# A change to a kernel

A Trainium2 kernel in raw Bass. Each change is traced through the code before it is run; then its result is given, and at the end why.

## The inputs

From the reference program:

~~~python
kernel_name = 'mk_prb_d2_jaxref_r8_999e2d'
~~~

The reference program's inputs, by name, type and shape:

~~~text
L0_attn_x: float32 [4, 512, 128]
L0_attn_Wq: float32 [128, 128]
L0_attn_Wk: float32 [128, 128]
L0_attn_Wv: float32 [128, 128]
L0_attn_Wo: float32 [128, 128]
L0_attn_bo: float32 [128]
L0_ffn_w_gate: int32 [384, 128]
L0_ffn_w_up: int32 [384, 128]
L0_ffn_w_down: int32 [128, 384]
L1_attn_w_qkv: float32 [3072, 128]
L1_attn_w_out: float32 [128, 1024]
L1_attn_b_out: float32 [128]
L1_ffn_g1: float32 [128]
L1_ffn_g2: float32 [128]
L1_ffn_w_down: float32 [128, 64]
L1_ffn_wq: float32 [64, 64]
L1_ffn_wk: float32 [64, 64]
L1_ffn_wv: float32 [64, 64]
L1_ffn_w_up: float32 [64, 128]
L1_ffn_router_w: float32 [128, 8]
L1_ffn_w1: float32 [8, 128, 256]
L1_ffn_w2: float32 [8, 256, 128]
L1_ffn_w3: float32 [8, 128, 256]
~~~

## The kernel

This version passes the check below. Parts that the changes do not touch are left out, as marked.

~~~python
from contextlib import ExitStack
import concourse.bass as bass
from concourse import mybir
import numpy as np
F32 = mybir.dt.float32
BF16 = mybir.dt.bfloat16
I32 = mybir.dt.int32
U32 = mybir.dt.uint32
ALU = mybir.AluOpType
ACT = mybir.ActivationFunctionType
AX = mybir.AxisListType
P = 128
BATCH, N, D = 4, 512, 128
T = N // P
H = 16
# ... lines 16 to 22 left out
LN_EPS, RMS_EPS, H_EPS = 1e-5, 1e-5, 1e-8
W_SCALE = 1.0 / 127.0
NEG = -1e30
R, C = 2, H // 2
G, GH = 4, 4
SLOT = 64
MROW = 48
Q_PARTS = (0, 1, 2, 0, 1, 0)
K_PARTS = (0, 0, 0, 1, 1, 2)
XT = T + 2
UNITS = G * XT // 2
SOFT = GH * T
P_RING = 6
L0_AT = 5
OT_AT = 6
# ... lines 38 to 61 stand in the diff
    order = []
# ... lines 63 to 72 stand in the diff
        return [("hidden", e, fc, k) for k in range(2)]
    def output(e, tiles=range(T)):
        return [("output", e, t) for t in tiles]
    def both(e):
        return hidden(e, 0) + output(e - 1, (0, 1)) + hidden(e, 1) + output(e - 1, (2, 3))
    places = {
        "start": hidden(0, 0) + hidden(0, 1),
        "gate": hidden(1, 0) + output(0) + hidden(1, 1),
# ... lines 81 to 87 stand in the diff
        "out0": hidden(6, 0) + output(5, (0, 1)), "norm1": hidden(6, 1) + output(5, (2, 3)),
        "xn1T": hidden(7, 0) + output(6, (0, 1)), "square": hidden(7, 1) + output(6, (2, 3)),
        "hT": output(7),
    })
    return places
BESIDE = beside_places()
EXPERT_ORDER = [item for items in BESIDE.values() for item in items]
def product_plan():
    plans = {}
    state = {}
    def begin(section):
        state.update(plan={}, uses=[0] * PLACES, signals=[0] * PLACES, order=[])
        plans[section] = (state["plan"], state["uses"], state["signals"])
    def use(place, *key, signalled=True):
        order = state["order"]
        since = order[len(order) - order[::-1].index(place):] if place in order else order
        shared = {o: state["uses"][o] for o in sharing(place) if o in since or place not in order}
        state["uses"][place] += 1
        state["signals"][place] += signalled
        order.append(place)
        state["plan"][key] = (place, state["uses"][place], state["signals"][place], shared)
    def expert(kind, e, *piece):
        if kind == "hidden" and piece[1] == 0:
            use(1 + piece[0] if e < MAX_FROM else 2, "ehid", e, piece[0])
        if kind == "output" and piece[0] == 0:
            use(BANK + 6 + e % 2, "ey", e)
    def beside(on, place):
        for item in BESIDE.get(place, []) if on else []:
# ... lines 116 to 138 stand in the diff
        elif piece[0] == 0:
            use(BANK + HOUT_BANK, "hout")
    def junction(b, n):
# ... lines 142 to 148 stand in the diff
            use(BANK + 4, "up1")
        if n:
            use(BANK + 3, "v0")
            use(3, "rope", 1)
        if b:
            use(BANK + 5, "tT")
            use(BANK + 4, "logit")
    def head(on):
        beside(on, "start")
        beside(on, "gate")
# ... lines 159 to 169 stand in the diff
        use(BANK + 1, "xn1T")
        beside(on, "xn1T")
        beside(on, "square")
        use(BANK + 3, "hT")
        beside(on, "hT")
        use(BANK + 0, "c")
        use(1, "rope", 2)
        use(BANK + 1, "v1")
    def rest():
        for key in projections(0):
            use(3, *key)
        for u in range(UNITS + 2):
            if u < UNITS:
                use(0, "hs", u)
                early, late = maxima_at(u)
                for n in early:
                    maxima(1, n)
            if u >= 2 and (u - 2) % 3 == 0:
                use(2, "hy", (u - 2) // 3, signalled=False)
            if u < UNITS:
                for kind, key in in_turn(pieces_at(u), late):
                    if kind == "piece":
                        use(3, *key)
                    else:
                        maxima(1, key)
# ... lines 195 to 208 left out
PLANS = product_plan()
# ... lines 210 to 222 left out
RINGS = {"hqk", "hv"}
def ring_before(plan):
    reader = {"hqk": "act", "hv": "act"}
    last, found = {}, {}
    for key, (pair, *_) in plan.items():
        before = last.get(pair)
# ... lines 229 to 232 left out
def build(nc, dram, out):
    ctx = ExitStack()
    with ctx:
        def sb(name, shape, dt=F32):
            return ctx.enter_context(nc.sbuf_tensor(name, shape, dt))
        psum = ctx.enter_context(nc.psum_tensor("psum", [P, 8, N], F32))
# ... lines 239 to 265 left out
        qs = sb("qs", [P, H, N], BF16)
        ks = sb("ks", [P, C, N], BF16)
        maxima = sb("maxima", [P, 2, SOFT])
        m_hi = sb("m_hi", [SOFT, 2, P], BF16)
        m_lo = sb("m_lo", [SOFT, 2, P], BF16)
        probs = sb("probs", [P, P_RING, N])
        v_aug = sb("v_aug", [P, T, H, 32])
# ... lines 273 to 275 left out
        aoT = sb("aoT", [P, N])
        cT = sb("cT", [64, N])
        coarse = sb("coarse", [P, 3, 2 * P])
        qT = [sb("qT", [P, 2, XT * P])]
        kT = [sb("kT", [P, 2, XT * P])]
        v_h = sb("v_h", [P, 2, XT, GH * HDH])
# ... lines 282 to 285 left out
        a_sum = sb("a_sum", [P, XT, H])
        a_rc = sb("a_rc", [P, 2, T, H])
# ... lines 288 to 290 left out
        silu = (aoT[:, :], o_sb[:, :])
# ... lines 292 to 307 left out
        setup_dve = sem("setup_dve")
        in_first = sem("in_first")
        in_rest = sem("in_rest")
# ... lines 311 to 328 left out
        m_hi_done = sem("m_hi_done", 2 * G)
        m_in = [sem(f"m_in{g}", 2 * M_DMAS * 16) for g in range(G)]
        pv_done = sem("pv_done", 2 * G * SOFT, prime=True)
        orc_done = sem("orc_done", 2 * G, prime=True)
# ... lines 333 to 336 left out
        hmax_done = sem("hmax_done", UNITS)
        hsub_done = sem("hsub_done", UNITS)
        hexp_done = sem("hexp_done", UNITS)
        hsum_done = sem("hsum_done", UNITS)
        habd_done = sem("habd_done", UNITS)
        hpv_done = sem("hpv_done", UNITS, prime=True)
# ... lines 343 to 347 left out
        def nth(s, b, k):
            assert k + s[2] > 0
# ... lines 350 to 353 left out
        def drain(b, *key):
            place, use, _, _ = PLANS[b.section][0][key]
            return drained[place][0], b.plan_count(1, place, use + 1)
        def room(b, *key):
            place, use, _, shared = PLANS[b.section][0][key]
            held = 2 if key[0] in RINGS and use > 1 and LAST_KIND[b.section][key] else 1
            return [(place, use - held)] + list(shared.items())
        def ends(b, *key):
            return filled[PLANS[b.section][0][key][0]][0], 1
        def frees(b, *key):
            return drained[PLANS[b.section][0][key][0]][0], 1
        def bank(b, *key):
            place, use, _, _ = PLANS[b.section][0][key]
            if place >= BANK:
                return place - BANK
            return 2 * place + (use % 2 if key[0] in RINGS else 0)
# ... lines 370 to 392 left out
        def _(sp):
            x_v = dram["x"].rearrange("b (t p) d -> b p t d", p=P)
            out_v = out.rearrange("b (t p) d -> b p t d", p=P)
            def stack(b, a):
                hd = (HD0, HD1)[a]
                rows = hd * C
                for r in range(R):
                    to = qs[SLOT * r + MROW:SLOT * r + MROW + 2, C * r:C * (r + 1), :]
                    sp.dma_start(to, zeros[0:2 * C, :]).then_inc(stack_in[a][0], 16)
                    if a == 1:
                        used = 6 * HD1
                        for p0 in range(used, MROW, 16):
                            n = min(16, MROW - p0)
                            sp.dma_start(ks[SLOT * r + p0:SLOT * r + p0 + n, :, :], zeros[0:n * C, :])\
                                .then_inc(stack_in[a][0], 16)
                for side, (dst, order) in enumerate(((qs, Q_PARTS), (ks, K_PARTS))):
                    sp.wait_ge(*nth(lo_done, b, side + 1 if a == 0 else 3))
                    for s, part in enumerate(order):
                        for r in range(R):
                            p0 = SLOT * r + hd * s
                            if side == 0:
                                to = qs[p0:p0 + hd, C * r:C * (r + 1), :]
                            else:
                                to = ks[p0:p0 + hd, :, :]
                            src = parts[rows * r:rows * (r + 1), side, part, :] if a == 0 else \
                                parts[64 * side + rows * r:64 * side + rows * (r + 1), 0, part, :]
                            sp.dma_start(to, src).then_inc(stack_in[a][0], 16)
            def maxima_rows(b, a, g):
                sp.wait_ge(*drain(b, "mT", a, g))
                c0 = g * GH // R
                for src, row in ((m_hi, MROW), (m_lo, MROW + 1)):
                    for r in range(R):
                        k = SOFT // R
                        to = qs[SLOT * r + row:SLOT * r + row + 1, C * r + c0:C * r + c0 + GH // R, :]
                        sp.dma_start(to, src[k * r:k * (r + 1), g % 2, :]).then_inc(m_in[g][0], 16)
# ... lines 428 to 430 left out
            def stacks(b, a):
                sp.wait_ge(*nth(pv_done, b, a * MAXIMA))
                stack(b, a)
            def rows(b, a):
                for g in range(G):
# ... lines 436 to 452 left out
            sp.wait_ge(setup_dve[0], SETUP_DVE)
# ... lines 454 to 457 left out
        def _(pool):
# ... lines 459 to 461 left out
            pool.memset(coarse[:, :, 2 * P - BLOCK:2 * P], 0.0).then_inc(setup_pool[0], 1)
            pool.memset(hidden[:, :, :], 0.0).then_inc(setup_pool[0], 1)
            pool.wait_ge(setup_pool[0], 5)
            for k, sign in enumerate((-1, 1)):
                pool.affine_select(out=hidden[:, k, :], in_=hidden[:, k, :], compare_op=ALU.is_ge, fill=NEG,
# ... lines 467 to 473 stand in the diff
                pool.tensor_tensor(rstd[i][:, :], var_eps[i][:, :], w["neg_half"][:, :], ALU.pow)\
                    .then_inc(done[0], 1)
            def norm0(b):
                pool.wait_ge(*nth(stats0_done, b, 2 * T))
                inverse_root(b, 0, rstd0_done, 0, mv[0][:, :, 1], 0)
                pool.wait_ge(*nth(xn_done, b, T))
                pool.tensor_tensor(x_sb[:, :, :], x_sb[:, :, :],
                                   w["bo"][:, :].unsqueeze(1).to_broadcast([P, T, D]), ALU.add)\
                    .then_inc(xb_done[0], 1)
            def head(b, moe):
                pool.wait_ge(*nth(stats1_done, b, 2 * T))
# ... lines 485 to 490 stand in the diff
                for level in range(1, LEVELS + 1):
                    pair = src.rearrange("p (n two) -> p n two", two=2)
                    if level > 1:
                        pool.wait_ge(*nth(coarse_done, b, level - 1))
                    pool.tensor_tensor(sums[:, at:at + width], pair[:, :, 0], pair[:, :, 1], ALU.add)\
# ... lines 496 to 498 left out
                at, to = 0, 0
                for level in range(1, LEVELS + 1):
# ... lines 501 to 503 left out
                    for kind, (odd, power) in enumerate(((1, level), (0, level), (0, 0))):
                        scale = w["halves"][:, power:power + 1].unsqueeze(2)\
                            .to_broadcast([P, half // BLOCK, BLOCK])
                        pool.tensor_tensor(
                            coarse[:, kind, to:to + half].rearrange("p (k i) -> p k i", i=BLOCK),
                            halves[:, :, odd, :], scale, ALU.mult).then_inc(coarse_done[0], 1)
                    at, to = at + width, to + half
            def rest(b, after):
                pool.wait_ge(*nth(xn1_done, b, T))
                pool.wait_ge(*nth(out_done, b, 0))
                pool.tensor_tensor(x1[:, :, :], x_sb[:, :, :],
                                   w["b_out"][:, :].unsqueeze(1).to_broadcast([P, T, D]), ALU.add)\
                    .then_inc(base_done[0], 1)
                for u in range(UNITS):
# ... lines 518 to 523 left out
            def junction(b, after):
# ... lines 525 to 530 left out
                pool.wait_ge(*drain(b, "hout"))
                pool.tensor_tensor(x1[:, :, :], x1[:, :, :], x2[:, :, :], ALU.add).then_inc(acc_done[0], 1)
            batches(pool, rest, junction, head, lambda b: None)
        def take_y(act, b, g):
            act.wait_ge(*nth(hpv_done, b, 3 * (g + 1)))
            for cc in range(2):
                ins = act.activation(wide[:, 2 * g + cc, :], psum[:, bank(b, "hy", g) + cc, :], ACT.Copy)
            ins.then_inc(*frees(b, "hy", g))
        @block.scalar
        def _(act):
# ... lines 541 to 543 left out
            for name in REST:
                act.dma_start(w[name][:], dram[name]).then_inc(in_rest[0], 16)
            act.wait_ge(in_first[0], 16 * len(FIRST))
            act.wait_ge(setup_pool[0], SETUP_POOL)
            def split(b, k, src, side):
# ... lines 549 to 553 left out
                act.activation(parts[:, side, 0, :], src, ACT.Copy).then_inc(hi_done[0], 1)
            def split_rest(b, k, src, side):
                act.wait_ge(*nth(rem_done, b, k + 1))
                act.activation(parts[:, side, 1, :], src, ACT.Copy).then_inc(mid_done[0], 1)
            def attention(b, a):
                for g in range(G):
                    for i in range(SOFT):
                        n = (a * G + g) * SOFT + i
                        width = N - (i % T) * P
                        act.wait_ge(*fill(b, "st", a, g, i))
                        act.wait_ge(*nth(pv_done, b, max(n - P_RING + 1, 0)))
                        act.activation(probs[:, n % P_RING, 0:width], psum[:, bank(b, "st", a, g, i), 0:width],
                                       ACT.Exp, scale=(1.0 / HD0, 1.0 / HD1 ** 0.5)[a])\
                            .then_inc(*frees(b, "st", a, g, i))
                        if i == LAG and g:
                            output(b, a, g - 1)
                output(b, a, G - 1)
            def take_ao(b, a):
                act.wait_ge(*fill(b, "aoT", a))
                act.activation(aoT[:, :], psum[:, bank(b, "aoT", a), :], ACT.Copy).then_inc(*frees(b, "aoT", a))
            def output(b, a, g):
                act.wait_ge(*nth(pv_done, b, (a * G + g + 1) * SOFT))
                if g:
                    act.wait_ge(*fill(b, "o", a, g - 1))
                act.activation(o_sb[:, :], psum[:, bank(b, "oT", a, g), :], ACT.Copy).then_inc(*frees(b, "oT", a, g))
            def expert(b, kind, e, *piece):
# ... lines 580 to 587 left out
                act.activation(esilu[fc], psum[:, bank(b, "ehid", e, fc), :], ACT.Silu)\
                    .then_inc(esilu_done[0], 1)
            def junction(b, after):
                if after:
                    act.wait_ge(*fill(after, "xnT"))
                    act.activation(xnT[:, :], psum[:, bank(after, "xnT"), :], ACT.Copy)\
                        .then_inc(*frees(after, "xnT"))
                if b:
                    take_ao(b, 1)
                if after:
                    act.wait_ge(*fill(after, "v0"))
                    act.activation(v_aug[:, :, :, 0:HD0],
                                   psum[:, bank(after, "v0"), :].rearrange("p (t h d) -> p t h d", t=T, h=H),
                                   ACT.Copy).then_inc(*frees(after, "v0"))
                    split(after, 0, rot[:, 0, :], 0)
                if b:
                    act.wait_ge(*fill(b, "tT"))
                    act.activation(hT[:, :], psum[:, bank(b, "tT"), :], ACT.Copy, scale=w["g2"][:, 0:1])\
                        .then_inc(*frees(b, "tT"))
# ... lines 607 to 613 left out
            def head(b, moe):
                beside(moe, "start", expert)
                beside(moe, "gate", expert)
                for f in range(FC0):
                    act.wait_ge(*fill(b, "ffn", f))
                    if f >= 2:
                        act.wait_ge(*drain(b, "ffn", f - 2))
# ... lines 621 to 627 stand in the diff
                beside(moe, "out0", expert)
                beside(moe, "norm1", expert)
                act.wait_ge(*fill(b, "xn1T"))
                act.activation(xn1T[:, :], psum[:, bank(b, "xn1T"), :], ACT.Copy).then_inc(*frees(b, "xn1T"))
                beside(moe, "xn1T", expert)
                beside(moe, "square", expert)
                act.wait_ge(in_rest[0], 16 * len(REST))
                act.wait_ge(*fill(b, "hT"))
                act.activation(h1T[:, :], psum[:, bank(b, "hT"), :], ACT.Copy, scale=w["g1"][:, 0:1])\
                    .then_inc(*frees(b, "hT"))
                beside(moe, "hT", expert)
                act.wait_ge(*fill(b, "c"))
                act.activation(cT[:, :], psum[0:64, bank(b, "c"), :], ACT.Copy).then_inc(*frees(b, "c"))
# ... lines 641 to 643 left out
                act.activation(v_aug[:, :, :, 0:HD1],
                               psum[:, bank(b, "v1"), 0:T * 64].rearrange("p (t h d) -> p t h d", t=T, h=H),
                               ACT.Copy).then_inc(*frees(b, "v1"))
            def rest(b, after):
                def take(key):
# ... lines 649 to 654 left out
                    if key[0] == "hqk":
                        _, _, cc, side, ext = key
                        n0, n = (0, N) if ext == 0 else (N, 2 * P)
                        act.activation((qT, kT)[side][g % 2][:, cc, n0:n0 + n], psum[:, bank(b, *key), 0:n],
                                       ACT.Copy).then_inc(*frees(b, *key))
                        return
                    tp = key[2]
                    if tp == 0 and g >= 2:
                        act.wait_ge(*nth(hpv_done, b, 3 * (g - 1)))
                    act.activation(v_h[:, g % 2, 2 * tp:2 * tp + 2, :],
                                   psum[:, bank(b, *key), :].rearrange("p (t n) -> p t n", t=2),
                                   ACT.Copy).then_inc(*frees(b, *key))
                for key in projections(0):
                    take(key)
                for u in range(UNITS + 2):
                    if u < UNITS:
# ... lines 671 to 694 left out
        def router_start(dve, b):
            link, steps = chain(dve, b, 0)
            dve.wait_ge(*fill(b, "logit"))
            dve.tensor_copy(logit[:, :, :], psum[:, bank(b, "logit"), 0:T * EXPERTS].rearrange(
                "p (t e) -> p t e", t=T)).then_inc(*frees(b, "logit"))
# ... lines 700 to 704 left out
            assert steps[0] == ROUTE_SUB
        def router_end(dve, b):
# ... lines 707 to 714 left out
            link(dve.tensor_tensor(route[:, 2, :, :], route[:, 2, :, :], route[:, 3, :, :], ALU.add))
            dve.wait_ge(*nth(route_exp, b, 1))
            link(dve.tensor_reduce(route_s[:, 0, :], route[:, 1, :, :], AX.X, ALU.add))
# ... lines 718 to 720 left out
            link(dve.tensor_reduce(route_s[:, 2, :], route[:, 4, :, :], AX.X, ALU.add))
            link(dve.reciprocal(route_s[:, 3, :], route_s[:, 2, :]))
            link(dve.tensor_tensor(route[:, 5, :, :], route[:, 4, :, :], wide_of(route_s[:, 3, :]), ALU.mult))
            assert steps[0] == ROUTE_STEPS, steps[0]
        def add_expert(dve, b, e):
# ... lines 726 to 730 left out
            for t in range(T):
                ins = dve.scalar_tensor_tensor(out=x1[:, t, :], in0=psum[:, bank(b, "ey", e), t * P:(t + 1) * P],
                                               scalar=route[:, 5, t, e:e + 1], in1=x1[:, t, :],
                                               op0=ALU.mult, op1=ALU.add)
            ins.then_inc(*frees(b, "ey", e))
# ... lines 736 to 747 stand in the diff
                dve.tensor_copy(w_f[name][:, :], w_int[name]).then_inc(setup_dve[0], 1)
            dve.wait_ge(setup_pool[0], SETUP_POOL)
            def norm_stats(b, k, src):
                done = (stats0_done, stats1_done)[k]
                for t in range(T):
# ... lines 753 to 767 left out
            def square_sums(b, k, src):
                apart(dve, 2 + k)
                for t in range(T):
                    dve.tensor_tensor_reduce(ao[:, t, :], src[:, t, :], src[:, t, :], 1.0 / D, 0.0,
                                             ALU.mult, ALU.add, rms[:, t:t + 1]).then_inc(ss_done[0], 1)
# ... lines 773 to 777 left out
            def rotate(b, k, i, table, side):
                key = ("rope", k)
                dve.wait_ge(*fill(b, *key))
                dve.tensor_tensor(rot[:, i, :], psum[:, bank(b, *key), :], w[table][:, 0, :], ALU.mult)\
                    .then_inc(rot_a[0], 1)
                dve.tensor_tensor(rot[:, i + 1, :], psum[:, bank(b, *key) + 1, :], w[table][:, 1, :], ALU.mult)\
                    .then_inc(*frees(b, *key))
                dve.wait_ge(*drain(b, *key))
                dve.tensor_tensor(rot[:, i, :], rot[:, i, :], rot[:, i + 1, :], ALU.add).then_inc(rot_done[0], 1)
            def split(b, k, i, side):
                dve.wait_ge(*nth(hi_done, b, k + 1))
                dve.tensor_tensor(rot[:, i, :], rot[:, i, :], parts[:, side, 0, :], ALU.subtract)\
                    .then_inc(rem_done[0], 1)
                dve.wait_ge(*nth(mid_done, b, k + 1))
                dve.tensor_tensor(parts[:, side, 2, :], rot[:, i, :], parts[:, side, 1, :], ALU.subtract)\
                    .then_inc(lo_done[0], 1)
            def row_maxima(b, a, g, i):
                t = i % T
                width = (t + 1) * P
                s = psum[:, bank(b, "smax", a, g, i), 0:width]
                dve.wait_ge(*fill(b, "smax", a, g, i))
                dve.tensor_reduce(maxima[:, g % 2, i:i + 1], s, AX.X, ALU.max)\
                    .then_inc(*frees(b, "smax", a, g, i))
            def negate_maxima(b, a, g):
                src = psum[0:SOFT, bank(b, "mT", a, g), 0:P]
                dve.wait_ge(*fill(b, "mT", a, g))
                if g >= 2:
                    dve.wait_ge(*nth(m_in[g - 2], b, M_DMAS * 16 * (a + 1)))
                dve.tensor_scalar(m_hi[:, g % 2, :], src, -1.0, None, ALU.mult).then_inc(m_hi_done[0], 1)
                dve.wait_ge(*nth(m_hi_done, b, a * G + g + 1))
                dve.scalar_tensor_tensor(out=m_lo[:, g % 2, :], in0=src, scalar=-1.0, in1=m_hi[:, g % 2, :],
                                         op0=ALU.mult, op1=ALU.subtract).then_inc(*frees(b, "mT", a, g))
            def normalise(b, a, g):
                hd = (HD0, HD1)[a]
                o = psum[:, bank(b, "o", a, g), :].rearrange("p (t j d) -> p t j d", t=T, j=GH)
                dve.wait_ge(*fill(b, "o", a, g))
                dve.reciprocal(o_rc[:, g % 2, :, :], o[:, :, :, HD0]).then_inc(orc_done[0], 1)
                dve.wait_ge(*nth(orc_done, b, a * G + g + 1))
                dve.tensor_tensor(
                    ao[:, :, 0:H * hd].rearrange("p t (h d) -> p t h d", d=hd)[:, :, g * GH:(g + 1) * GH, :],
                    o[:, :, :, 0:hd], o_rc[:, g % 2, :, :].unsqueeze(3).to_broadcast([P, T, GH, hd]), ALU.mult)\
                    .then_inc(*frees(b, "o", a, g))
            def maxima_step(b, a, n):
                g, i = divmod(n, SOFT)
# ... lines 822 to 832 stand in the diff
                        stats0(after)
                    if after and n == NORM0_AT + 8:
                        norm0(after)
                    if a == 1 and n in ENDINGS:
                        ending(b, *ENDINGS[n])
                normalise(b, a, G - 1)
            def widen(b, t):
                dve.tensor_copy(rc_wide[:, t % 2, :, :],
                                a_rc[:, 1, t, :].unsqueeze(2).to_broadcast([P, H, HDH]))\
                    .then_inc(wide_rc[0], 1)
# ... lines 843 to 850 stand in the diff
                    widen(b, 0)
                    widen(b, 1)
                elif kind == "spread":
                    t, half = piece
                    y = wide[:, 4 * half:4 * half + 4, t * P:(t + 1) * P]
                    if t == 0 and half == 0:
                        dve.wait_ge(*drain(b, "hy", G - 1))
                    dve.wait_ge(*fill(b, "spread", t, half))
                    dve.tensor_tensor(y, psum[:, bank(b, "spread", t, half), :].rearrange("p (c n) -> p c n", c=4),
                                      y, ALU.mult).then_inc(*frees(b, "spread", t, half))
                    if half == 1 and t + 2 < T:
                        widen(b, t + 2)
                elif piece[0] == T - 1:
                    dve.wait_ge(*nth(base_done, b, 1))
                    dve.wait_ge(*fill(b, "hout"))
                    dve.tensor_tensor(x1[:, :, :], psum[:, bank(b, "hout"), :].rearrange("p (t d) -> p t d", t=T),
                                      x1[:, :, :], ALU.add).then_inc(*frees(b, "hout"))
            def expert(b, kind, e, *piece):
# ... lines 869 to 876 left out
                dve.tensor_tensor(wide[:, 2 * (e % 2) + fc, :], psum[:, bank(b, "ehid", e, fc) + 1, :],
                                  esilu[fc], ALU.mult).then_inc(*frees(b, "ehid", e, fc))
            def junction(b, after):
# ... lines 880 to 882 left out
                if b:
                    dve.wait_ge(*fill(b, "up1"))
                    dve.tensor_tensor(x2[:, :, :], psum[:, bank(b, "up1"), :].rearrange("p (t d) -> p t d", t=T),
                                      xn1[:, :, :], ALU.add).then_inc(*frees(b, "up1"))
# ... lines 887 to 898 left out
            def head(b, moe):
                beside(moe, "start", expert)
                if moe:
                    router_end(dve, moe)
                beside(moe, "gate", expert)
                for f in range(FC0):
                    dve.wait_ge(*nth(silu_done, b, f + 1))
                    dve.scalar_tensor_tensor(out=wide[:, L0_AT + f, :], in0=psum[:, bank(b, "ffn", f) + 1, :],
# ... lines 907 to 913 stand in the diff
                dve.wait_ge(*nth(xb_done, b, 1))
                dve.wait_ge(*fill(b, "out0"))
                dve.tensor_tensor(x_sb[:, :, :], psum[:, bank(b, "out0"), :].rearrange("p (t d) -> p t d", t=T),
                                  x_sb[:, :, :], ALU.add).then_inc(*frees(b, "out0"))
                dve.wait_ge(*drain(b, "out0"))
# ... lines 919 to 931 left out
            def rest(b, after):
                def extract(u):
                    kind = 0 if u % 3 < 2 else 1
                    pair = psum[:, bank(b, "hs", u):bank(b, "hs", u) + 2, :].rearrange("p k (h n) -> p (k h) n", n=P)
# ... lines 936 to 938 left out
                    for q in range(4):
                        rows = slice(32 * q, 32 * q + 32)
                        ins = dve.tensor_tensor(
                            s32[rows, u % 2, :, :], pair[rows, :, rows],
                            w["band"][rows, kind, :].unsqueeze(1).to_broadcast([32, 2 * GH, 32]), ALU.add)
                    ins.then_inc(*frees(b, "hs", u))
# ... lines 945 to 947 left out
                def turn(u):
                    g, tp = u // 3, u % 3
                    dve.wait_ge(*nth(hexp_done, b, u + 1))
                    dve.tensor_reduce(
                        a_sum[:, 2 * tp:2 * tp + 2, GH * g:GH * (g + 1)].rearrange("p t (c r) -> p r t c", r=R),
                        a32[:, u % 2, :, :].rearrange("p (r t c) n -> p r t c n", r=R, t=2), AX.X, ALU.add)\
# ... lines 954 to 960 left out
                for u in range(UNITS + 1):
                    early, late = maxima_at(u) if u < UNITS else ([], [])
                    for n in early:
                        maxima_step(b, 1, n)
                    if u < UNITS:
# ... lines 966 to 968 left out
                    for n in late:
                        maxima_step(b, 1, n)
# ... lines 971 to 978 left out
        def _(pe):
            ident = w["ident"][:, :]
            used = {"first": [], "body": [], "last": []}
            seen = {}
            def product(b, *key):
# ... lines 984 to 988 left out
                return bank(b, *key)
            def turn4(b, key, src, ready, n0, parts_of=P):
                k = product(b, *key)
                for t in range(T):
                    if ready is not None:
                        pe.wait_ge(*nth(ready, b, n0 + t + 1))
                    ins = pe.transpose(psum[0:parts_of, k, t * P:(t + 1) * P], src[:, t, 0:parts_of], ident)
                ins.then_inc(*ends(b, *key))
            def scores_q(b, a, g, i):
                r, cc, t = i // (SOFT // R), i // T % (GH // R), i % T
                c = g * GH // R + cc
                k = product(b, "smax", a, g, i)
                pe.matmul(psum[:, k, 0:(t + 1) * P], qs[:, C * r + c, t * P:(t + 1) * P],
                          ks[:, c, 0:(t + 1) * P], start=True, stop=True)
                pe.matmul(psum[:, k, t * P:(t + 1) * P], ident_b[:, :], hidden[:, 0, :], start=False, stop=True,
                          skip_group_check=True).then_inc(*ends(b, "smax", a, g, i))
            def turn_maxima(b, a, g):
                k = product(b, "mT", a, g)
                pe.wait_ge(*drain(b, "smax", a, g, SOFT - 1))
                pe.transpose(psum[0:SOFT, k, 0:P], maxima[:, g % 2, :], ident).then_inc(*ends(b, "mT", a, g))
            def scores_k(b, a, g, i):
                j, kb = i // T, i % T
                h = g * GH + j
                k = product(b, "st", a, g, i)
                if i == 0:
                    pe.wait_ge(*nth(m_in[g], b, 16 * M_DMAS * (a + 1)))
                pe.matmul(psum[:, k, 0:N - kb * P], ks[:, h // R, kb * P:(kb + 1) * P],
                          qs[:, C * (h % R) + h // R, kb * P:N], start=True, stop=True)
                pe.matmul(psum[:, k, 0:P], ident_b[:, :], hidden[:, 1, :], start=False, stop=True,
                          skip_group_check=True).then_inc(*ends(b, "st", a, g, i))
            def weigh(b, a, g, i):
                j, kb = i // T, i % T
                n = (a * G + g) * SOFT + i
                k = bank(b, "oT", a, g)
                pe.wait_ge(*drain(b, "st", a, g, i))
                pe.matmul(psum[32 * j:32 * j + 32, k, kb * P:N], v_aug[:, kb, g * GH + j, :],
                          probs[:, n % P_RING, 0:N - kb * P], start=(kb == 0), stop=(kb == T - 1),
                          skip_group_check=True).then_inc(pv_done[0], 1)
            def turn_output(b, a, g):
                k = product(b, "o", a, g)
                pe.wait_ge(*drain(b, "oT", a, g))
                for t in range(T):
                    ins = pe.transpose(psum[:, k, t * P:(t + 1) * P], o_sb[:, t * P:(t + 1) * P], ident)
                ins.then_inc(*ends(b, "o", a, g))
            def ending(b, kind, *piece):
                if kind == "asum":
                    k = product(b, "asum")
# ... lines 1036 to 1045 stand in the diff
                    k = product(b, "spread", t, half)
                    pe.wait_ge(*nth(wide_rc, b, t + 1))
                    for c in range(4):
                        h = 2 * (4 * half + c)
                        ins = pe.transpose(psum[:, k, c * P:(c + 1) * P],
                                           rc_wide[:, t % 2, h:h + 2, :].rearrange("p h d -> p (h d)"), ident)
                    ins.then_inc(*ends(b, "spread", t, half))
                else:
                    t = piece[0]
                    k = bank(b, "hout")
                    if t == 0:
                        product(b, "hout")
                    pe.wait_ge(*drain(b, "spread", t, 1))
                    for c in range(8):
                        ins = pe.matmul(psum[:, k, t * P:(t + 1) * P], wide[:, c, t * P:(t + 1) * P],
                                        w["out"][:, c, :], start=(t == 0 and c == 0), stop=(c == 7),
                                        skip_group_check=True)
                    if t == T - 1:
                        ins.then_inc(*ends(b, "hout"))
            def maxima_step(b, a, n):
                g, i = divmod(n, SOFT)
                if n == 0:
                    pe.wait_ge(*nth(stack_in[a], b, 16 * STACK_DMAS[a]))
# ... lines 1069 to 1076 stand in the diff
                    if g < G:
                        scores_k(b, a, g, i)
                    if i == LAG and g < G:
# ... lines 1080 to 1085 stand in the diff
                        ending(b, *ENDINGS[n])
                turn_output(b, a, G - 1)
            def turn_ao(b, a):
                k = product(b, "aoT", a)
                pe.wait_ge(*drain(b, "o", a, G - 1))
                for t in range(T):
                    ins = pe.transpose(psum[:, k, t * P:(t + 1) * P], ao[:, t, :], ident)
                ins.then_inc(*ends(b, "aoT", a))
            def expert(b, kind, e, *piece):
                if kind == "hidden":
                    fc, i = piece
                    k = bank(b, "ehid", e, fc)
# ... lines 1098 to 1105 left out
                k = bank(b, "ey", e)
# ... lines 1107 to 1110 left out
                for fc in range(FC1):
                    ins = pe.matmul(psum[:, k, t * P:(t + 1) * P],
                                    wide[:, 2 * (e % 2) + fc, t * P:(t + 1) * P],
                                    w["w2"][:, e * FC1 + fc, :], start=(t == 0 and fc == 0),
                                    stop=(fc == FC1 - 1), skip_group_check=True)
# ... lines 1116 to 1119 left out
            pe.wait_ge(setup_dve[0], SETUP_DVE)
# ... lines 1121 to 1126 left out
            def junction(b, after):
# ... lines 1128 to 1134 left out
                if b:
                    k = product(b, "up1")
                    pe.wait_ge(*drain(b, "aoT", 1))
                    for t in range(T):
                        ins = pe.matmul(psum[:, k, t * P:(t + 1) * P], aoT[0:64, t * P:(t + 1) * P],
# ... lines 1140 to 1156 left out
            def head(b, moe):
                beside(moe, "start", expert)
                beside(moe, "gate", expert)
                for f in range(FC0):
                    bk = product(b, "ffn", f)
                    for k, name in enumerate(("gate", "up")):
                        ins = pe.matmul(psum[:, bk + k, :], w_f[name][:, f * P:(f + 1) * P], xnT[:, :],
# ... lines 1164 to 1170 stand in the diff
                turn_ao(b, 0)
                bk = product(b, "out0")
                pe.wait_ge(*drain(b, "aoT", 0))
                pe.wait_ge(*drain(b, "ffn", FC0 - 1))
                for t in range(T):
                    pe.matmul(psum[:, bk, t * P:(t + 1) * P], aoT[:, t * P:(t + 1) * P], w["o0"][:, :],
                              start=(t == 0), stop=False, skip_group_check=True)
                    for f in range(FC0):
                        ins = pe.matmul(psum[:, bk, t * P:(t + 1) * P], wide[:, L0_AT + f, t * P:(t + 1) * P],
                                        w_f["down"][:, f * P:(f + 1) * P], start=False, stop=(f == FC0 - 1),
                                        skip_group_check=True)
# ... lines 1182 to 1184 left out
                pe.wait_ge(in_rest[0], 16 * len(REST))
# ... lines 1186 to 1204 left out
            def rest(b, after):
                def project(key):
                    k = product(b, *key)
                    g = key[1]
                    if key[0] == "hqk":
                        _, _, cc, side, ext = key
                        lhs = w["qkv"][:, side * H * HDH + (2 * g + cc) * P:][:, 0:P]
                        if g == 0 and ext == 1:
                            pe.wait_ge(*nth(coarse_done, b, COARSE_STEPS))
                        rhs, n = (xn1T[:, :], N) if ext == 0 else (coarse[:, side, :], 2 * P)
                        pe.matmul(psum[:, k, 0:n], lhs, rhs, start=True, stop=True).then_inc(*ends(b, *key))
                        return
                    for i in range(2):
# ... lines 1218 to 1220 left out
                        ins = pe.matmul(psum[:, k, i * GH * HDH:(i + 1) * GH * HDH], lhs,
                                        w["qkv"][:, 2 * H * HDH + g * GH * HDH:][:, 0:GH * HDH],
                                        start=True, stop=True)
                    ins.then_inc(*ends(b, *key))
                def hscores(u, steps):
                    g, tp = u // 3, u % 3
                    k = product(b, "hs", u)
                    if tp == 0:
                        pe.wait_ge(*drain(b, "hqk", g, 1, 1, 1))
                    for i in range(2):
                        t = 2 * tp + i
                        for j in range(GH):
                            rows = slice(64 * (j % 2), 64 * (j % 2) + 64)
                            m = 2 * i + j // 2
                            for n in steps[:1] if GH * i + j else []:
                                maxima_step(b, 1, n)
# ... lines 1237 to 1241 left out
                    assert not steps
                def hweigh(u):
                    g, tp = u // 3, u % 3
                    k = bank(b, "hy", g)
                    if tp == 0:
                        product(b, "hy", g)
                        pe.wait_ge(*drain(b, "hv", g, XT // 2 - 1))
                    pe.wait_ge(*nth(habd_done, b, u + 1))
                    for i in range(2):
                        t = 2 * tp + i
                        for j in range(GH):
# ... lines 1253 to 1256 left out
                            for level in (range(0, 1) if t < T else range(1, 2) if t == T
                                          else range(2, LEVELS + 1)):
                                if level == 0:
                                    to, n = y[:, t * P:(t + 1) * P], P
                                    rhs = a_bd[:, u % 2, (j % 2) * GH + 2 * i + j // 2, :]
                                else:
                                    span = 2 * BLOCK << level
                                    n = N // span * BLOCK
                                    to = y.rearrange("p (k s) -> p k s", s=span)[
# ... lines 1266 to 1269 left out
                                ins = pe.matmul(to, v, rhs, start=(t == 0), stop=(level == LEVELS),
                                                skip_group_check=True)
# ... lines 1272 to 1274 left out
                for u in range(UNITS + 2):
                    if u < UNITS:
                        early, late = maxima_at(u)
                        hscores(u, early)
                    if u >= 2:
                        hweigh(u - 2)
                    if u < UNITS:
                        for kind, key in in_turn(pieces_at(u), late):
                            if kind == "piece":
                                project(key)
                            else:
                                maxima_step(b, 1, key)
# ... lines 1287 to 1291 left out
            for section, keys in used.items():
                plan = list(PLANS[section][0])
                assert keys == plan, [(section, u, k) for u, k in zip(keys, plan) if u != k][:3]
M_DMAS = 2 * R
STACK_DMAS = (2 * 6 * R + R, 2 * 6 * R + R + 2 * R)
# ... lines 1297 to 1303 stand in the diff
    "bo": [P, P], "neg_half": [P, T], "eps": [P, 2, T], "halves": [P, LEVELS + 1],
    "qkv": [P, 3 * H * HDH], "out": [P, 8, P], "b_out": [P, P], "g1": [P, 1], "g2": [P, 1],
    "down1": [P, 64], "qk1": [64, 2, P], "v1": [64, 64], "up1": [64, P], "router": [P, EXPERTS],
    "w1": [P, EXPERTS, F], "w3": [P, EXPERTS, F], "w2": [P, EXPERTS * FC1, P],
    "rope1": [P, 2, N], "band": [P, 2, 32], "scatter": [P, 2, N], "numbers": [P, EXPERTS],
}
FIRST = ["qk0", "ident", "v0", "gate", "up", "rope0", "o0", "down", "bo", "neg_half", "eps"]
REST = [k for k in RESIDENT if k not in FIRST]
def head_order(hd):
    r, d, c = np.meshgrid(np.arange(R), np.arange(hd), np.arange(C), indexing="ij")
    return ((R * c + r) * hd + d).reshape(-1)
# ... lines 1315 to 1320 left out
def constants():
    p = np.arange(P)
    c = {"ident": np.eye(P, dtype=np.float32), "rope0": rope_table(HD0)}
# ... lines 1324 to 1379 left out
~~~

## The check

Each version is built for the chip and then run in the instruction-level simulator with its race detector on. The run must end, and the outputs must be finite and agree with the reference within bounds. A version can fail by a data race, a semaphore race, a deadlock, NaN or inf, wrong values, a read of memory that it has not written, or a refusal by the build. The simulator fills memory that was never written with NaN and refuses most reads of bytes that still belong to an earlier tile. The race detector takes semaphore waits and drains, with what follows from them, as order. Queue order serves between TensorE's matmuls and transposes, except in the row-tile case below; on another engine it does not order a compute instruction's write after an earlier compute instruction's read, whatever the distance. It also counts as data races, when nothing orders them, two engines on one PSUM bank and 32-partition quadrant, reads included; two matmuls from different row tiles of one tiling mode into one bank and quadrant; and two Pool instructions in which different Q7 cores both read or both write the same 16 partitions, the cores being counted from each operand's start partition. A wait on an engine's compute instruction covers its earlier compute instructions. Most reads of SBUF or PSUM bytes last written under another tensor's name are refused, padding included.

## Change 1, to the kernel above

~~~diff
--- before.py
+++ after.py
@@ -38,24 +38,34 @@
 MT_AT = 3
 LAG = 3
 MAXIMA = G * SOFT
+AHEAD, BESIDE_FROM = (2 * SOFT, 3 * SOFT), (0, 24)
 MAX_FROM = 4
 MAX1_FROM = 3
 BANK, PLACES = 4, 12
 def sharing(place):
     return [BANK + 2 * place, BANK + 2 * place + 1] if place < BANK else [(place - BANK) // 2]
-SMAX_BANKS, MT_BANK = ((0, 1, 2), (2, 3)), 3
-ST_BANKS, O_T_BANKS, O_BANKS = ((0, 1, 2, 3), (0, 1, 2)), ((4, 5), (3, 5)), ((6, 7), (6, 6))
+ST_BANKS, O_T_BANK, O_BANK = (0, 1, 2), 3, 6
+def smax_bank(a, n):
+    early, late = (((0, 1, 2), (4, 5)), ((2, 3), (5, 7)))[a]
+    banks = early if n < AHEAD[a] else late
+    return banks[n % len(banks)]
+def mt_bank(a, g):
+    return (3 if g < 1 else 7, 3 if g < 2 else 4)[a]
 SPREAD_BANK, HOUT_BANK = 7, 4
 NORM0_AT = 34
 ENDINGS = {1: ("asum",)}
 for _t in range(T):
-    ENDINGS.update({6 + 6 * _t: ("spread", _t, 0), 8 + 6 * _t: ("spread", _t, 1), 11 + 6 * _t: ("hout", _t)})
+    ENDINGS.update({4 + 6 * _t: ("spread", _t, 0), 6 + 6 * _t: ("spread", _t, 1), 9 + 6 * _t: ("hout", _t)})
 def pieces_at(u):
     g = u // 3 + 1
     if g >= G:
         return []
     return projections(g)[4 * (u % 3):4 * (u % 3 + 1)]
 def projections(g):
+    if g == 0:
+        return [("hqk", 0, cc, side, 0) for cc in range(2) for side in range(2)] + \
+            [("hv", 0, tp) for tp in range(T // 2)] + \
+            [("hqk", 0, cc, side, 1) for cc in range(2) for side in range(2)] + [("hv", 0, XT // 2 - 1)]
     return [("hqk", g, cc, side, ext) for cc in range(2) for side in range(2) for ext in range(2)] + \
         [("hv", g, tp) for tp in range(XT // 2)]
 def in_turn(pieces, steps):
@@ -63,10 +73,15 @@
     for k in range(max(len(pieces), len(steps))):
         order += [("piece", p) for p in pieces[k:k + 1]] + [("step", n) for n in steps[k:k + 1]]
     return order
+def maximum_beside(a, n):
+    k = n - BESIDE_FROM[a] + AHEAD[a]
+    return [k] if AHEAD[a] <= k < MAXIMA else []
+def last_turn(a):
+    return BESIDE_FROM[a] + MAXIMA - AHEAD[a] + MT_AT - 1
 def maxima_at(u):
     if u < MAX1_FROM:
         return [], []
-    lo, hi = [(u + k - MAX1_FROM) * MAXIMA // (UNITS - MAX1_FROM) for k in range(2)]
+    lo, hi = [(u + k - MAX1_FROM) * AHEAD[1] // (UNITS - MAX1_FROM) for k in range(2)]
     return list(range(lo, (lo + hi) // 2)), list(range((lo + hi) // 2, hi))
 def beside_places():
     def hidden(e, fc):
@@ -81,7 +96,7 @@
         "ffn": output(1) + hidden(2, 0) + hidden(2, 1) + both(3),
     }
     pieces = both(4) + both(5)
-    assert 2 * len(pieces) <= MAXIMA
+    assert 2 * len(pieces) <= AHEAD[0]
     for k, piece in enumerate(pieces):
         places["max", 2 * k + 1] = [piece]
     places.update({
@@ -116,23 +131,25 @@
             expert(*item)
     def maxima(a, n):
         g, i = divmod(n, SOFT)
-        use(BANK + SMAX_BANKS[a][n % len(SMAX_BANKS[a])], "smax", a, g, i)
+        use(BANK + smax_bank(a, n), "smax", a, g, i)
         if g and i == MT_AT:
-            use(BANK + MT_BANK, "mT", a, g - 1)
-        if n == MAXIMA - 1:
-            use(BANK + MT_BANK, "mT", a, G - 1)
+            use(BANK + mt_bank(a, g - 1), "mT", a, g - 1)
     def attention(a):
         for n in range(MAXIMA + LAG):
             g, i = divmod(n, SOFT)
             if g < G:
-                use(BANK + ST_BANKS[a][n % len(ST_BANKS[a])], "st", a, g, i)
+                use(BANK + ST_BANKS[n % len(ST_BANKS)], "st", a, g, i)
             if i == LAG and g < G:
-                use(BANK + O_T_BANKS[a][g % 2], "oT", a, g, signalled=False)
+                use(BANK + O_T_BANK, "oT", a, g, signalled=False)
+            for k in maximum_beside(a, n):
+                maxima(a, k)
+            if n == last_turn(a):
+                use(BANK + mt_bank(a, G - 1), "mT", a, G - 1)
             if g and i == OT_AT:
-                use(BANK + O_BANKS[a][(g - 1) % 2], "o", a, g - 1)
+                use(BANK + O_BANK, "o", a, g - 1)
             if a == 1 and n in ENDINGS:
                 ending(*ENDINGS[n])
-        use(BANK + O_BANKS[a][(G - 1) % 2], "o", a, G - 1)
+        use(BANK + O_BANK, "o", a, G - 1)
     def ending(kind, *piece):
         if kind != "hout":
             use(BANK + SPREAD_BANK, kind, *piece)
@@ -142,7 +159,7 @@
         if n:
             use(BANK + 2, "xnT")
         if b:
-            use(BANK + O_BANKS[1][0], "aoT", 1)
+            use(BANK + O_BANK, "aoT", 1)
         if n:
             use(0, "rope", 0)
         if b:
@@ -159,11 +176,11 @@
         for f in range(FC0):
             use((0, 3)[f % 2], "ffn", f)
         beside(on, "ffn")
-        for n in range(MAXIMA):
+        for n in range(AHEAD[0]):
             maxima(0, n)
             beside(on, ("max", n))
         attention(0)
-        use(BANK + O_BANKS[0][0], "aoT", 0)
+        use(BANK + O_BANK, "aoT", 0)
         use(BANK + 0, "out0")
         beside(on, "out0")
         beside(on, "norm1")
@@ -467,7 +484,6 @@
                                    base=0, pattern=[[sign, P]], channel_multiplier=-sign)\
                     .then_inc(setup_pool[0], 1)
             pool.wait_ge(in_first[0], 16 * len(FIRST))
-            pool.wait_ge(in_rest[0], 16 * len(REST))
             def inverse_root(b, i, done, k, src, eps):
                 pool.tensor_tensor(var_eps[i][:, :], src, w["eps"][:, eps, :], ALU.add).then_inc(done[0], 1)
                 pool.wait_ge(*nth(done, b, 2 * k + 1))
@@ -485,6 +501,7 @@
                 inverse_root(b, 1, rstd_done, 0, mv[1][:, :, 1], 0)
                 pool.wait_ge(*nth(ss_done, b, T))
                 inverse_root(b, 1, rstd_done, 1, rms[:, :], 1)
+                pool.wait_ge(in_rest[0], 16 * len(REST))
                 pool.wait_ge(*drain(b, "xn1T"))
                 pool.wait_ge(*nth(hpv_done, b, 0))
                 src, at, width = xn1T[:, :], 0, N // 2
@@ -621,7 +638,7 @@
                     act.activation(silu[f % 2], psum[:, bank(b, "ffn", f), :], ACT.Silu, scale=W_SCALE)\
                         .then_inc(silu_done[0], 1)
                 beside(moe, "ffn", expert)
-                for n in range(G * SOFT):
+                for n in range(AHEAD[0]):
                     beside(moe, ("max", n), expert)
                 attention(b, 0)
                 take_ao(b, 0)
@@ -736,12 +753,9 @@
         @block.vector
         def _(dve):
             dve.memset(zeros[:, :], 0.0).then_inc(setup_dve[0], 1)
-            dve.memset(ks[:, :, :], 0.0).then_inc(setup_dve[0], 1)
+            dve.memset(ks[:, :, :], 1.0).then_inc(setup_dve[0], 1)
             for k, s in enumerate(primed):
                 dve.memset(scratch[:, 8 + k:9 + k], 0.0).then_inc(s, 1)
-            dve.wait_ge(setup_dve[0], 2)
-            for r in range(R):
-                dve.memset(ks[SLOT * r + 32:SLOT * (r + 1), :, :], 1.0).then_inc(setup_dve[0], 1)
             dve.wait_ge(in_first[0], 16 * len(FIRST))
             dve.tensor_copy(ident_b[:, :], w["ident"][:, :]).then_inc(setup_dve[0], 1)
             for name in ("gate", "up", "down"):
@@ -822,11 +836,13 @@
                 row_maxima(b, a, g, i)
                 if g and i == MT_AT:
                     negate_maxima(b, a, g - 1)
-                if n == MAXIMA - 1:
-                    negate_maxima(b, a, G - 1)
             def attention(b, a, after):
                 for n in range(MAXIMA):
                     g, i = divmod(n, SOFT)
+                    for k in maximum_beside(a, n):
+                        maxima_step(b, a, k)
+                    if n == last_turn(a):
+                        negate_maxima(b, a, G - 1)
                     if g and i == OT_AT:
                         normalise(b, a, g - 1)
                     if after and n == NORM0_AT:
@@ -843,8 +859,10 @@
             def ending(b, kind, *piece):
                 if kind == "asum":
                     dve.wait_ge(*fill(b, "asum"))
-                    dve.tensor_scalar(a_rc[:, 0, :, :], psum[:, bank(b, "asum"), 0:T * H].rearrange(
-                        "p (t h) -> p t h", t=T), H_EPS, None, ALU.add).then_inc(*frees(b, "asum"))
+                    dve.scalar_tensor_tensor(
+                        out=a_rc[:, 0, :, :], in0=psum[:, bank(b, "asum"), 0:T * H].rearrange(
+                            "p (t h) -> p t h", t=T), scalar=H_EPS, in1=a_sum[:, 0:T, :],
+                        op0=ALU.add, op1=ALU.add).then_inc(*frees(b, "asum"))
                     dve.wait_ge(*drain(b, "asum"))
                     dve.reciprocal(a_rc[:, 1, :, :], a_rc[:, 0, :, :]).then_inc(arc_done[0], 1)
                     dve.wait_ge(*nth(arc_done, b, 1))
@@ -907,7 +925,7 @@
                                              scalar=W_SCALE * W_SCALE, in1=silu[f % 2],
                                              op0=ALU.mult, op1=ALU.mult).then_inc(*frees(b, "ffn", f))
                 beside(moe, "ffn", expert)
-                for n in range(MAXIMA):
+                for n in range(AHEAD[0]):
                     maxima_step(b, 0, n)
                     beside(moe, ("max", n), expert)
                 attention(b, 0, None)
@@ -1036,10 +1054,9 @@
                     pe.wait_ge(*nth(hsum_done, b, UNITS))
                     for t in range(T):
                         to = psum[:, k, t * H:(t + 1) * H]
-                        pe.matmul(to, ident, a_sum[:, t, :], start=(t == 0), stop=False, skip_group_check=True)
                         for i in range(2):
                             ins = pe.matmul(to, w["scatter"][:, i, t * P:(t + 1) * P], a_sum[:, T + i, :],
-                                            start=False, stop=(i == 1), skip_group_check=True)
+                                            start=(t == 0 and i == 0), stop=(i == 1), skip_group_check=True)
                     ins.then_inc(*ends(b, "asum"))
                 elif kind == "spread":
                     t, half = piece
@@ -1069,8 +1086,6 @@
                 scores_q(b, a, g, i)
                 if g and i == MT_AT:
                     turn_maxima(b, a, g - 1)
-                if n == MAXIMA - 1:
-                    turn_maxima(b, a, G - 1)
             def attention(b, a):
                 for n in range(MAXIMA + LAG):
                     g, i = divmod(n, SOFT)
@@ -1080,6 +1095,10 @@
                         product(b, "oT", a, g)
                     if n >= LAG:
                         weigh(b, a, *divmod(n - LAG, SOFT))
+                    for k in maximum_beside(a, n):
+                        maxima_step(b, a, k)
+                    if n == last_turn(a):
+                        turn_maxima(b, a, G - 1)
                     if g and i == OT_AT:
                         turn_output(b, a, g - 1)
                     if a == 1 and n in ENDINGS:
@@ -1164,7 +1183,7 @@
                                         start=True, stop=True)
                     ins.then_inc(*ends(b, "ffn", f))
                 beside(moe, "ffn", expert)
-                for n in range(MAXIMA):
+                for n in range(AHEAD[0]):
                     maxima_step(b, 0, n)
                     beside(moe, ("max", n), expert)
                 attention(b, 0)
@@ -1297,7 +1316,7 @@
 COARSE_STEPS = LEVELS * 4
 ROUTE_SUB = T + 1
 ROUTE_STEPS = 2 * T + 12
-SETUP_DVE = 2 + R + 4
+SETUP_DVE = 2 + 4
 SETUP_POOL = 7
 RESIDENT = {
     "qk0": [P, 4, P], "v0": [P, P], "o0": [P, P], "rope0": [P, 2, N], "ident": [P, P],
~~~

### Trace

1. Hunks in order.
 - Constants: `AHEAD` = (32, 48) and `BESIDE_FROM` = (0, 24). `smax_bank` gives a=0 banks 0,1,2 then 4,5, and a=1 banks 2,3 then 5,7. `mt_bank` gives a=0 bank 3 then 7, and a=1 bank 3 for g<2, else 4. `ST_BANKS` 0,1,2, `O_T_BANK` 3, `O_BANK` 6. `ENDINGS` moves two steps earlier. `projections(0)` is reordered.
 - `maximum_beside`, `last_turn` and `maxima_at`: maxima steps split between ahead and beside.
 - `beside_places`: the assert uses `AHEAD[0]`.
 - `product_plan`: maxima, attention, aoT and head uses.
 - Pool: the `in_rest` wait moves from setup into `head`.
 - Act, DVE and PE: head loops run to `AHEAD[0]`, and attention loops gain beside steps and `last_turn`.
 - DVE setup: `ks` is all ones, and two memsets go.
 - "asum": the identity matmul goes, and DVE adds `a_sum` itself.
 - `SETUP_DVE` becomes 6.

2. Setup. Increments of `setup_dve`: zeros 1, ks 1, ident_b 1, three `w_f` copies, total 6 = `2 + 4`. The removed `wait_ge(setup_dve[0], 2)` ordered the rewriting of ks only, and that rewriting is gone. Do ones in rows 0..47 of a slot leak? With hd = D/H = 8, `stack` for a=0 writes `ks[SLOT*r + 8*s ...]` for s=0..5, which is rows 0..47, after SP's `sp.wait_ge(setup_dve[0], SETUP_DVE)`. Rows 48 and up stay 1.0 as before. The value 0.0 in rows 0..31 was never needed.

3. The moved `in_rest` wait. Which Pool reads precede it now? `inverse_root` reads "eps" and "neg_half", and `norm0` reads "bo"; all three are in `FIRST`, already waited for. "halves" is read after the new place, and "b_out" in `rest` comes later still. Does DVE lean on Pool's old wait for "rope1"? `rotate` waits for `fill(b, "rope", 2)`, and PE issues that product after `pe.wait_ge(in_rest[0], 16 * len(REST))` in its head. That line closes it for rope1.

4. "asum". PE: for t=0, i=0 start is True, which on the PSUM page's account clears the bits of the whole bank; t=1..3 at i=0 find clear bits and overwrite, and i=1 accumulates. DVE: in0 is PSUM [P,4,16], in1 is SBUF `a_sum[:, 0:T, :]` [P,4,16], so there is one PSUM input, which is legal. The sum psum + H_EPS + a_sum equals the old one. Are the `a_sum` writes ordered? PE waits for `hsum_done` at UNITS and DVE waits for PE's fill, so the earlier DVE writes are covered.

5. Attention a=0. Beside steps: n=0 gives k=32 (bank 4), n=1 gives k=33 (bank 5), n=31 gives k=63. `mT` g=0 falls at k=19 in the head (bank 3); g=1 at k=35, n=3 (bank 7); g=2 at k=51, n=19; g=3 at `last_turn(0)` = 0+64-32+3-1 = 34. Scores of group 1 start at n=16, group 2 at 32, group 3 at 48, so each `m_in` wait comes after its turn has been issued.
 Does the single oT bank stall? `product("oT", 0, 1)` at n=19 needs Act's `output(b, 0, 0)`, which comes after st (1,3). `scores_k` at n=19 is issued just before that product, and the pv count 16 is issued by n=18. No cycle there.

6. Maxima ring of two. `row_maxima` for g=2 overwrites `maxima[:, 0, :]`, which the transpose for g=0 reads. That transpose is on PE before the g=2 `scores_q`, and DVE waits for that product's fill. `maxima_rows` touches only columns of group g in qs, whose `scores_q` fed the drained `mT`. Ordered.

7. Attention a=1 against the endings. `ENDINGS`: asum at 1; spread at 4,6,10,12,16,18,22,24; hout at 9,15,21,27. Beside steps: n=24 gives k=48 (bank 5), n=25 gives k=49 (bank 7), n=26 gives k=50 (bank 5), n=27 gives k=51 (bank 7).
 Bank 7: the last spread is at n=24, after that step's maximum, which uses bank 5. Smax 49 at n=25 waits for the spread's drain, which DVE gives in its ending at n=24. No cycle there.

8. Bank 4. `HOUT_BANK` = 4, and `mt_bank(1, 2)` = 4. When is `mT` (1, 2)? At k=51: divmod(51, 16) = (3, 3), and i = 3 equals `MT_AT`, so `turn_maxima(b, 1, 2)` runs at n = 51-48+24 = 27. And hout t=3 is at 9+18 = 27, the same step.
 Order within PE's step 27: `scores_k`, `weigh`, then `for k in maximum_beside(a, n): maxima_step(b, a, k)`, and only later `ending(b, *ENDINGS[n])`. So the transpose comes before the last hout matmuls.

9. What does the transpose wait for? In the plan, `use(BANK + HOUT_BANK, "hout")` is made once, at n=9 (t=0). No use of bank 4 lies between 9 and 27: st has 0..2, oT 3, o 6, smax 5 and 7, spread 7. So `mT` (1, 2) is the next use, and `room` returns `(place, use - 1)`, which is the drain of hout. The wait itself is in the omitted lines 984 to 988 of `product`, but `room` is its printed source.
 The hout drain is DVE's `.then_inc(*frees(b, "hout"))` in the ending with `piece[0] == T - 1`, after `fill(b, "hout")`. That fill comes from PE's `if t == T - 1: ins.then_inc(...)`, behind the waiting transpose in PE's queue. PE waits for an increment that only its own later instruction can lead to.

10. Can DVE break it? DVE at n=27 runs `maxima_step` (51) first: `negate_maxima(b, 1, 2)` waits for fill `mT` (1, 2), which PE never issues; its hout ending lies behind that. Both engines stop. The build's key check does not catch this: plan and PE order agree (st, smax 51, mT, with hout registered at n=9). Were the room wait absent, the transpose would clear hout's accumulation bits in the bank, so that path is broken too.

11. Remaining: `last_turn(1)` = 24+64-48+2 = 42, `mT` g=3 in bank 4, after hout. The `projections(0)` order is shared by plan, PE and Act, and `drain(b, "hqk", 0, 1, 1, 1)` still names its last hqk entry.

12. Weighing: one fault was found, certain on every schedule in the first batch that reaches second attention step 27. The forecast is a hang with PE at the mT transpose for group 2 and DVE at its fill; nothing earlier was found to fail.

Verdict before the run: it deadlocks (chance of passing: 4 in 100).

### Result

The version deadlocked.

~~~text
DeadlockException: Deadlock detected!
simulate(): machine quiescent with 6 timeline(s) still parked — deadlock:
  Core 0: DVE waits for PE, PE waits for DVE.
  The program has branches, so an instruction said to be still to come may never run.
  Core 0: DVE is stuck at I-9430 (FusedRegOps, just before kernel.py:820): filled_8 (Sem108) is 17 and must be >= 19. PE I-6563 (Matmult, kernel.py:1026) would add 1, but comes 1 instruction after I-6562, where PE is stuck; 25 more instructions would add to it.
  Core 0: PE is stuck at I-6562 (EventSemaphore, just before kernel.py:1026): drained_8 (Sem120) is 17 and must be >= 18. DVE I-3487 (TensorScalarPtr, kernel.py:822) would add 1, but comes 3 instructions after I-9430, where DVE is stuck; 25 more instructions would add to it.
  Core 0: SP is stuck at I-171 (DMACopy, kernel.py:444): drained_8 (Sem120) is 17 and must be >= 19. DVE I-3487 (TensorScalarPtr, kernel.py:822) would add 1, but comes 3 instructions after I-9430, where DVE is stuck; 25 more instructions would add to it.
  Core 0: ACT is stuck at I-1332 (RegisterAlu, just before kernel.py:582): filled_5 (Sem105) is 44 and must be >= 45. PE I-6235 (Matmult, kernel.py:1035) adds 1 on each pass of its loop, and PE is stuck in that loop at I-6562; 75 more instructions would add to it.
  Core 0: PL is stuck at I-449 (TensorTensor, kernel.py:488): stats0_done (Sem131) is 8 and must be >= 16. DVE I-3524 (BNStats, kernel.py:767) would add 1, but comes 21 instructions after I-9430, where DVE is stuck; 7 more instructions would add to it.
~~~

## Trying a fix

Steps 8 to 10 found it: PE needs `drained_8` (bank 4) at 18, hout's drain; DVE needs `filled_8` at 19, group 2's mT. `mt_bank` set it off. Group 2 needs a bank without an open product; bank 6 lies idle between `o` at steps 22 and 38.

~~~diff
--- before.py
+++ after.py
@@ -51,5 +51,5 @@
     return banks[n % len(banks)]
 def mt_bank(a, g):
-    return (3 if g < 1 else 7, 3 if g < 2 else 4)[a]
+    return (3 if g < 1 else 7, (3, 3, O_BANK, 4)[g])[a]
 SPREAD_BANK, HOUT_BANK = 7, 4
 NORM0_AT = 34
~~~

The transpose at step 27 now waits for the drain of `o` (1, 0), which DVE gives at step 22, so PE goes on to the last hout matmuls. The next `o`, at step 38, waits for DVE's `negate_maxima` at step 27. Plan, PE, DVE and SP all take the bank from the plan, so counts follow. Group 3 keeps bank 4, after hout. What remains is a second fault hidden behind the hang in left-out lines. Chance of passing: 88 in 100.

The patched version passed the check.

The run confirms that with group 2's mT in bank 6 the hang is gone and nothing behind it fails; it was not run on a chip. The patch cures the fault: the room wait stays, and an earlier DVE instruction, `normalise` at step 22, now meets it. Nothing of the change is given up; one entry of `mt_bank` moves, and the mT now shares a bank with the `o` products. No other printed place needs mending.

## Why change 1 failed

The rule comes from the code: a new use of a PSUM place waits for the drain of its previous use, `[(place, use - held)]` in `room`. Here `held` is 1; it can be 2 only for the products of `RINGS`. A product filled over several loop steps therefore holds its bank until it is drained, which comes after its last matmul. Before the change every mT was in bank 3, away from hout, and was issued ahead of the attention loop that uses it.

A chip would hang as well: the program's semaphore waits form the circle, and PE's queue reorders only LDWEIGHTS. Not run on a chip.

The trace in hindsight. The forecast was right. Step 8 decided it, with both uses of bank 4 at n = 27, and steps 9 and 10 closed the circle.

Step 9 rested on the left-out lines of `product`; the message settles that doubt with PE's wait for drained_8 >= 18.

One side remark in step 10 calls a path broken, which it is, but for a wrong reason: the transpose "would clear hout's accumulation bits in the bank, so that path is broken too". By n = 27 hout's t = 0 to 2 sums are complete, and t = 3 would overwrite where bits are clear, then accumulate. The damage would be the transpose overwriting `psum[0:SOFT, k, 0:P]`, which is part of hout's t = 0 result (not run).

Step 1 is loose in two places that do not bear on the hang: in `ENDINGS` the spread and hout entries move but `asum` stays at step 1, and only the attention loops of DVE and PE, not Act's, gain the beside steps and `last_turn`.

The placing of group 3 in bank 4 at n = 42, step 11, holds: the patched version keeps it there, behind hout's drain, and passes.

To carry over. When a change moves a product to another PSUM bank or step, list the uses of that bank, above all those whose filling spans several loop steps, and check that no engine has to wait for the new use, or for room for it, before its own instruction that ends the filling or the draining of the old one.
